# A change to a kernel

A Trainium2 kernel in raw Bass. Each change is traced through the code before it is run; then its result is given, and at the end why.

## The inputs

The reference program's inputs, by name, type and shape:

~~~text
L0_attn_hidden_states: float32 [8, 512, 128]
L0_attn_Wq: float32 [128, 128]
L0_attn_bq: float32 [128]
L0_attn_Wk: float32 [128, 128]
L0_attn_bk: float32 [128]
L0_attn_Wv: float32 [128, 128]
L0_attn_bv: float32 [128]
L0_attn_Wo: float32 [128, 128]
L0_attn_bo: float32 [128]
L0_attn_lambda_q1: float32 [16]
L0_attn_lambda_k1: float32 [16]
L0_attn_lambda_q2: float32 [16]
L0_attn_lambda_k2: float32 [16]
L0_attn_ln_w: float32 [128]
L0_attn_ln_b: float32 [128]
L0_ffn_W1: float32 [8, 128, 512]
L0_ffn_b1: float32 [8, 512]
L0_ffn_W2: float32 [8, 512, 128]
L0_ffn_b2: float32 [8, 128]
~~~

## The kernel

This version passes the check below. Parts that the changes do not touch are left out, as marked.

~~~python
import concourse.bass as bass
from concourse import mybir
from contextlib import ExitStack
F32 = mybir.dt.float32
BF16 = mybir.dt.bfloat16
I32 = mybir.dt.int32
ALU = mybir.AluOpType
ACT = mybir.ActivationFunctionType
AX = mybir.AxisListType
P = 128
B, S, D = 8, 512, 128
HEADS, HD = 8, 16
HALF = HEADS // 2
C = S // P
NT = B * C
EXP = 8
FF = 4 * D
FC = FF // P
FT = NT + (EXP * (P - 1)) // P
LAM_INIT = 0.8
OUT_SCALE = 1.0 - LAM_INIT
EPS = 1e-5
SCALE = 1.0 / HD ** 0.5
PARTS = 3
Q_PART = [0, 1, 2, 0, 1, 0]
K_PART = [0, 0, 0, 1, 1, 2]
MAX_ROW = len(Q_PART) * HD
KROWS = MAX_ROW + PARTS
VW = 32
STK = 3
PR = 8
T_B2, T_W1, T_B1 = 0, D, D + FF
TW = D + FF + FC
LAG = 24
LN_GROUPS = ((0, 1), (1, 4), (4, 8))
POOL_NORM = (6, 7)
STATS_AT = (-60, -59, -58, -57, -55, -54, -52, -50)
SHIFT_AT = (-58.5, -56.5, -49)
NORM_AT = (-58, -56, -55.8, -55.6, -48.5, -48.4, -48.6, -48.3)
FOLD_QK_AT = -61
QKV_AT = (-57.9, 4, 40, 72, 104, 136, 168, 200)
FIRST_PROJECT = (-49.6, -49.5)
FIRST_SPLIT = (-49.4, -49.3)
FIRST_STACK = (-49.2, -49.1, -48.9, -48.8)
ROUTE_AT = (-47, -46, -40.5)
TOKENS_AT = -45
ROWS_AT = (-44, -43, -43.9, -42.9)
POOL_ROWS = (2, 3)
INVERT_AT = -40
W2_AT = -48.35
B1_AT = -49.45
TABLE_AT = -40.2
FFN_FIRST = 6.0
FFN_PACE = 5.3
H1, D0, D1 = 1.01, 3.3, 3.85
TT = 1.5
EXP_OFF, PV_OFF = 0.2, 3.5
GATHER_PACE = 3.9
Z_SLACK = 4
FOLD_AT = 9
GATE_STEPS = 4
POOL_FINISH = (5, 6)
DVE_FINISH = tuple(b for b in range(B) if b not in POOL_FINISH)
FINISH_AT = (8.1, 8.2, 12.1, 12.2, 14.5, 8.1, 8.2, 18)
ROW_GROUPS = 4
RING = 3
WB = 3
XS = 3
def schedule():
    steps = []
    def at(time, *step):
        steps.append((time, len(steps), step))
    for b in range(B):
        at(STATS_AT[b], "stats", b)
        at(NORM_AT[b], "norm", b)
        at(NORM_AT[b] + 0.01, "store_xn", b)
        qkv = QKV_AT[b]
        at(qkv, "transpose_x", b)
# ... lines 79 to 111 left out
    for q in range(ROW_GROUPS):
        at(ROWS_AT[q], "rows", q)
    at(INVERT_AT, "invert")
    t = FFN_FIRST
    for f in range(FT):
        at(t - 6, "load_tile", f)
        at(t - TT, "turn_tile", f)
        at(t, "hidden", f, 0)
        at(t + H1, "hidden", f, 1)
        at(t + D0, "down_first", f)
        at(t + D1, "down", f)
        at(t + D1 + 0.5, "store_tile", f)
        t += FFN_PACE
    at(t + 1, "reload_x")
    for b in range(B):
        at(t + 2 + GATHER_PACE * b, "gather", b)
    last = 32 * B + LAG
    at(last + 4.5, "gate")
    for b in range(B):
        at(last + FINISH_AT[b], "finish", b)
    return [s for _, _, s in sorted(steps)]
def gated_attention_moe(nc, x, wq, bq, wk, bk, wv, bv, wo, bo, lq1, lk1, lq2, lk2,
                        ln_w, ln_b, w1, b1, w2, b2, out):
    steps = schedule()
    uses, fills = {}, {}
    for s in steps:
        if s == ("route", 1) or s[0] in ("invert", "transpose_x", "project", "values", "turn_max", "turn_o", "turn_z",
                                         "project_o", "bias_o", "b1", "turn_tile", "down_first", "hidden"):
            uses[s] = len(set(uses.values()))
        elif s[0] == "down":
            uses[s] = uses[("down_first", s[1])]
        if s in uses and s[0] != "down_first":
            fills[s] = len(fills) + 1
    x_v = x.rearrange("b (p c) d -> b p c d", c=C)
    out_v = out.rearrange("b (p c) d -> b p c d", c=C)
    xn_rows = nc.dram_tensor("xn_rows", (NT * P, D), F32, kind="Internal").ap()
    sorted_y = nc.dram_tensor("sorted_y", (FT * P, D), F32, kind="Internal").ap()
    ctx = ExitStack()
    with ctx:
        def sb(name, shape, dt=F32):
            return ctx.enter_context(nc.sbuf_tensor(name, shape, dt))
        def bank(name):
            return ctx.enter_context(nc.psum_tensor(name, [P, 512], F32))
        def sem(name):
            return ctx.enter_context(nc.semaphore(name))
        ident = sb("ident", [P, P])
        before = sb("before", [P, P])
        ones = sb("ones", [P, P])
        iota_bf = sb("iota_bf", [P, P], BF16)
        row_of = sb("row_of", [P, 1])
        iota = sb("iota", [P, 40])
        neg_half = sb("neg_half", [P, NT])
        wq_sb = sb("wq_sb", [P, D])
# ... lines 165 to 186 left out
        yg = xn
# ... lines 188 to 225 left out
        tiles_of = sb("tiles_of", [P, EXP])
        tile_end = sb("tile_end", [P, EXP])
        tile_base = sb("tile_base", [P, EXP])
        base = sb("base", [P, EXP])
        slot_f = sb("slot_f", [P, NT])
        slot = sb("slot", [P, NT], I32)
        texp_f = sb("texp_f", [P, FT])
        texp = sb("texp", [P, FT], I32)
        inverse = sb("inverse", [P, FT], I32)
        inverse_f = sb("inverse_f", [P, FT])
        xs = sb("xs", [P, XS, D])
        xsT = sb("xsT", [P, 2, P])
        pair = sb("pair", [P, WB, 2 * TW])
        x_again = table[:, 0:NT * D].rearrange("p (t d) -> p t d", d=D)
        hT = sb("hT", [P, 2, 2 * FC, P])
        work = hT[:, :, :, :].rearrange("p a k n -> p (a k n)")
        cmp = work[:, 0:512]
        onehot = work[:, 512:768].rearrange("p (e t) -> p e t", e=EXP)
        seen = work[:, 768:1024].rearrange("p (e t) -> p e t", e=EXP)
        zeros = work[:, 1024:1024 + EXP * NT]
        in_tile = work[:, 1280:1280 + NT * FT // 2].bitcast(BF16).rearrange("p (t f) -> p t f", f=FT)
        slot_row_i = work[:, 1904:1904 + NT].bitcast(I32)
        slot_tile_i = work[:, 1936:1936 + NT].bitcast(I32)
        slot_row = work[:, 1968:1968 + NT]
        slot_tile = work[:, 2000:2000 + NT]
        iota_i = work[:, 1280:1280 + P].bitcast(I32)
        row_of_i = work[:, 1408:1409].bitcast(I32)
        flat_pair = pair[:, :, :].rearrange("p a w -> p (a w)")
        at_row = flat_pair[:, 0:NT * P // 2].bitcast(BF16).rearrange("p (t r) -> p t r", r=P)
        token = (flat_pair[:, NT * P // 2:NT * P // 2 + NT * FT].bitcast(BF16)
                 .rearrange("p (t k f) -> p t k f", k=2, f=FT))
        y_sb = sb("y_sb", [P, 2, D])
        score_bank = [bank("score0"), bank("score1")]
        exp_bank = [bank("exp0"), bank("exp1")]
        pv_bank = bank("pv_bank")
        ring = [bank(f"ring{i}") for i in range(RING)]
        consts_ready = sem("consts_ready")
        iota_ready = sem("iota_ready")
        dve_consts = sem("dve_consts")
        small_loaded = sem("small_loaded")
        expert_loaded = sem("expert_loaded")
# ... lines 267 to 307 left out
        zT_ready = sem("zT_ready")
        s_ready = sem("s_ready")
        xn_stored = sem("xn_stored")
        slots_ready = sem("slots_ready")
        at_row_ready = sem("at_row_ready")
        pool_row_ready = sem("pool_row_ready")
        token_ready = sem("token_ready")
        slots_split = sem("slots_split")
        inverse_ready = sem("inverse_ready")
        count_ready = sem("count_ready")
        seen_ready = sem("seen_ready")
        texp_ready = sem("texp_ready")
        tile_loaded = [sem(f"tile_loaded{i}") for i in range(XS)]
        pair_loaded = [sem(f"pair_loaded{i}") for i in range(WB)]
        xsT_ready = sem("xsT_ready")
        hid_ready = [sem(f"hid_ready{j}") for j in range(2)]
        y_ready = sem("y_ready")
        y_stored = [sem(f"y_stored{i}") for i in range(2)]
        gathered = [sem(f"gathered{b}") for b in range(B)]
        gate_ready = sem("gate_ready")
        out_ready = sem("out_ready")
        pool_out_ready = sem("pool_out_ready")
        out_stored = sem("out_stored")
        dve_chain = sem("dve_chain")
        pool_chain = sem("pool_chain")
        act_chain = sem("act_chain")
        block = ctx.enter_context(nc.Block())
        def row(ap):
            return ap.rearrange("(a n) -> a n", a=1)
        SMALL = 6
        def finish(eng, ops, b, link):
            eng.wait_ge(gate_ready, b * GATE_STEPS // B + 1)
            eng.wait_ge(x_reloaded[b], 16)
            eng.wait_ge(s_ready, b + 1)
            tok = slice(C * b, C * b + C)
            link(ops.tensor_tensor(s_sb[:, tok, :], s_sb[:, tok, :], yg[:, tok, :], ALU.mult))
            return ops.tensor_tensor(s_sb[:, tok, :], s_sb[:, tok, :], x_again[:, tok, :], ALU.add)
        def find_rows(eng, ops, q):
            eng.wait_ge(slots_split, 1)
            for t in range(NT // ROW_GROUPS * q, NT // ROW_GROUPS * (q + 1)):
                last = ops.tensor_scalar(at_row[:, t, :], iota_bf[:, :], slot_row[:, t:t + 1], None, ALU.is_equal)
            return last
        @block.sync
        def _(sp):
            def load_x(b):
                sp.dma_start(xin[:, C * b:C * b + C, :], x_v[b]).then_inc(x_loaded[b], 16)
# ... lines 354 to 362 left out
            sp.dma_start(tab[:, 0:EXP, T_B2:T_B2 + D],
                         b2.unsqueeze(0).to_broadcast([P, EXP, D])).then_inc(expert_loaded, 16)
            sp.dma_start(tab[:, EXP, T_B2:T_B2 + D], b2[0:1].to_broadcast([P, D])).then_inc(expert_loaded, 16)
            sp.dma_start(wv_sb[:, :], wv).then_inc(small_loaded, 16)
            sp.dma_start(bv_sb[:, :], row(bv).to_broadcast([P, D])).then_inc(small_loaded, 16)
            sp.dma_start(wo_sb[:, :], wo).then_inc(small_loaded, 16)
            sp.dma_start(bo_sb[:, :], row(bo).to_broadcast([P, D])).then_inc(small_loaded, 16)
            sp.dma_start(lnw_sb[:, :], ln_w.rearrange("(p a) -> p a", a=1)).then_inc(small_loaded, 16)
            sp.dma_start(lnb_sb[:, :], ln_b.rearrange("(p a) -> p a", a=1)).then_inc(small_loaded, 16)
            def stack(queue, b, j):
                i, half = divmod(j, 2)
                dst, order = ((qs, Q_PART), (ks, K_PART))[i]
                for blk in range(3 * half, 3 * half + 3):
                    queue.dma_start(dst[blk * HD:(blk + 1) * HD, b % STK, :, :],
                                    parts[:, i, order[blk], :]).then_inc(stacked[b % STK], 16)
            for s in steps:
                kind = s[0]
                if kind == "stack":
                    b, j = s[1:]
                    sp.wait_ge(low_ready, 2 * b + j // 2 + 1)
                    if b >= STK:
                        sp.wait_ge(exp_done, 32 * (b - STK + 1))
                    stack(sp, b, j)
                elif kind == "store_xn":
                    b = s[1]
                    sp.wait_ge(xn_ready[b], 1)
                    sp.dma_start(xn_rows.rearrange("(p t) d -> p t d", t=NT)[:, C * b:C * b + C, :],
                                 xn[:, C * b:C * b + C, :]).then_inc(xn_stored, 16)
                elif kind == "ones":
                    sp.wait_ge(dve_consts, 1)
                    for slot_b in range(STK):
                        sp.dma_start(ks[MAX_ROW:KROWS, slot_b, :, :],
                                     ones_bf[:, :].unsqueeze(1).to_broadcast([PARTS, HEADS, S])).then_inc(ones_stacked, 16)
                elif kind == "load_w2":
                    for e in range(EXP):
                        sp.dma_start(w2_tab[:, e, :, :],
                                     w2[e].rearrange("(c p) n -> p c n", p=P)).then_inc(w2_loaded, 16)
                    sp.dma_start(w2_tab[:, EXP, :, :],
                                 w2[0].rearrange("(c p) n -> p c n", p=P)).then_inc(w2_loaded, 16)
                elif kind == "turn_max":
# ... lines 403 to 407 left out
                elif kind == "load_tile":
                    f = s[1]
                    if f == 0:
                        sp.wait_ge(texp_ready, 1)
                        sp.wait_ge(inverse_ready, 1)
                        sp.wait_ge(table_ready, 1)
                        sp.wait_ge(b1_ready, 1)
                    if f >= WB:
                        sp.wait_ge(y_ready, f - WB + 1)
                    e = sp.value_load(texp[0:1, f:f + 1], min_val=0, max_val=EXP - 1)
                    sp.dma_start(pair[:, f % WB, :], table[:, bass.ds(e * TW, 2 * TW)]).then_inc(pair_loaded[f % WB], 16)
                elif kind == "store_tile":
                    f = s[1]
                    sp.wait_ge(y_ready, f + 1)
                    sp.dma_start(sorted_y[f * P:(f + 1) * P, :], y_sb[:, f % 2, :]).then_inc(y_stored[f % 2], 16)
                elif kind == "reload_x":
                    for i in range(WB):
                        sp.wait_ge(pair_loaded[i], 16 * len(range(i, FT, WB)))
                    for b in range(B):
                        sp.dma_start(x_again[:, C * b:C * b + C, :], x_v[b]).then_inc(x_reloaded[b], 16)
                elif kind == "finish":
                    b = s[1]
                    if b in POOL_FINISH:
                        sp.wait_ge(pool_out_ready, POOL_FINISH.index(b) + 1)
# ... lines 432 to 436 left out
        def _(pool):
            chain = [0]
            def link(ins):
                chain[0] += 1
                ins.then_inc(pool_chain, 1)
                pool.wait_ge(pool_chain, chain[0])
            g = nc.gpsimd
            link(g.memset(ident[:, :], 0.0))
# ... lines 445 to 456 left out
            for s in steps:
                kind = s[0]
                if kind == "shift":
                    first, end = LN_GROUPS[s[1]]
                    tok = slice(C * first, C * end)
                    pool.wait_ge(stats_ready, end)
                    link(g.tensor_scalar(var_eps[:, tok], mv[:, tok, 1], EPS, None, ALU.add))
                    g.tensor_tensor(rstd[:, tok], var_eps[:, tok], neg_half[:, 0:C * (end - first)],
                                    ALU.pow).then_inc(rstd_ready, 1)
                elif kind == "norm" and s[1] in POOL_NORM:
                    b = s[1]
                    pool.wait_ge(shift_ready, 1 + [b >= end for _, end in LN_GROUPS].index(False))
                    for t in range(C * b, C * b + C):
                        last = g.tensor_scalar(xn[:, t, :], xin[:, t, :], rstd[:, t:t + 1], shift[:, t:t + 1],
                                               ALU.mult, ALU.add)
                    last.then_inc(xn_ready[b], 1)
                elif kind == "rows" and s[1] in POOL_ROWS:
                    find_rows(pool, g, s[1]).then_inc(pool_row_ready, 1)
                elif kind == "table":
                    pool.wait_ge(expert_loaded, 16 * 5)
                    tab = table[:, :].rearrange("p (e w) -> p e w", e=EXP + 1)
                    g.tensor_tensor(tab[:, 0:EXP, T_B2:T_B2 + D], tab[:, 0:EXP, T_B2:T_B2 + D],
                                    tab[:, 1:EXP + 1, T_B2:T_B2 + D], ALU.add).then_inc(table_ready, 1)
                elif kind == "load_tile":
                    f = s[1]
                    if f == 0:
                        pool.wait_ge(inverse_ready, 1)
                        pool.wait_ge(xn_stored, 16 * B)
                    if f >= XS:
                        pool.wait_ge(xsT_ready, f - XS + 1)
                    pool.indirect_dma_start(
                        xs[:, f % XS, :], None, xn_rows,
                        bass.IndirectOffsetOnAxis(ap=inverse[:, f:f + 1], axis=0)).then_inc(tile_loaded[f % XS], 16)
                elif kind == "split" and s[1] == 0:
                    i = s[2]
                    pool.wait_ge(mid_ready, i + 1)
                    g.tensor_tensor(parts[:, i, 2, :], rest[:, i, :], parts[:, i, 1, :],
                                    ALU.subtract).then_inc(low_ready, 1)
                elif kind == "split" and s[1] >= 2:
                    b, i = s[1:]
                    n = 2 * b + i
                    pool.wait_ge(rest_ready, n + 1)
                    if b >= 1:
                        pool.wait_ge(stacked[(b - 1) % STK], 12 * 16 * ((b - 1) // STK + 1))
                    g.tensor_copy(parts[:, i, 1, :], rest[:, i, :]).then_inc(mid_ready, 1)
                    pool.wait_ge(mid_ready, n + 1)
                    g.tensor_tensor(parts[:, i, 2, :], rest[:, i, :], parts[:, i, 1, :],
                                    ALU.subtract).then_inc(low_ready, 1)
                elif kind == "norm_o":
                    b = s[1]
                    pool.wait_ge(stats_o_ready, b + 1)
                    if b >= 1:
                        pool.wait_ge(z_ready, b)
                    link(g.tensor_scalar(var_eps_o[:, :], mv_o[:, :, 1], EPS, None, ALU.add))
                    link(g.tensor_tensor(rstd_o[:, :], var_eps_o[:, :], neg_half[:, 0:C], ALU.pow))
                    link(g.tensor_scalar(shift_o[:, :], mv_o[:, :, 0], -1.0, None, ALU.mult))
                    g.tensor_tensor(shift_o[:, :], shift_o[:, :], rstd_o[:, :], ALU.mult).then_inc(rstd_o_ready, 1)
                elif kind == "finish" and s[1] in POOL_FINISH:
                    finish(pool, g, s[1], link).then_inc(pool_out_ready, 1)
                elif kind == "gather":
                    if s[1] == 0:
                        for i in range(2):
                            pool.wait_ge(y_stored[i], 16 * len(range(i, FT, 2)))
                        pool.wait_ge(slots_ready, 1)
                    for t in range(C * s[1], C * s[1] + C):
                        pool.indirect_dma_start(
                            yg[:, t, :], None, sorted_y,
                            bass.IndirectOffsetOnAxis(ap=slot[:, t:t + 1], axis=0)).then_inc(gathered[t // C], 16)
        @block.scalar
        def _(act):
            a = nc.scalar
            act.dma_start(wq_sb[:, :], wq).then_inc(qk_loaded, 16)
            act.dma_start(wk_sb[:, :], wk).then_inc(qk_loaded, 16)
            for i, vec in enumerate((bq, bk)):
                act.dma_start(qk_bias[:, i:i + 1], vec.rearrange("(h d) -> d h", d=HD),
                              allow_slow_non_contiguous=True).then_inc(qk_loaded, 16)
            act.dma_start(lams[:, 0, :], row(lq1).to_broadcast([P, HD])).then_inc(lam_dots, 16)
            act.dma_start(lams[:, 1, :], row(lq2).to_broadcast([P, HD])).then_inc(lam_dots, 16)
            act.dma_start(lams[:, 2, :], row(lk1).to_broadcast([P, HD])).then_inc(lam_dots, 16)
            act.dma_start(lams[:, 3, :], row(lk2).to_broadcast([P, HD])).then_inc(lam_dots, 16)
            act.dma_start(b1_rows[:, :], b1.rearrange("e (c p) -> (e c) p", p=P)).then_inc(b1_loaded, 16)
            for s in steps:
                kind = s[0]
                shared = ring[uses[s] % RING] if s in uses else None
                if kind == "fold_qk":
                    act.wait_ge(qk_loaded, 16 * 4)
                    for i, w in enumerate((wq_sb, wk_sb)):
                        last = a.activation(wqk[:, i, :].rearrange("p (d h) -> p h d", d=HD),
                                            w[:, :].rearrange("p (h d) -> p h d", d=HD), ACT.Copy)
                    last.then_inc(qk_folded, 1)
                elif kind == "transpose_x" and s[1] == 0:
                    act.wait_ge(shared_filled, fills[s])
                    a.activation(xT[:, 0, :], shared[:, :], ACT.Copy).then_inc(xT_ready, 1)
                elif kind == "norm" and s[1] not in POOL_NORM:
                    b = s[1]
                    act.wait_ge(shift_ready, 1 + [b >= end for _, end in LN_GROUPS].index(False))
                    for t in range(C * b, C * b + C):
                        last = a.activation(xn[:, t, :], xin[:, t, :], ACT.Identity,
                                            bias=shift[:, t:t + 1], scale=rstd[:, t:t + 1])
                    last.then_inc(xn_ready[b], 1)
                elif kind == "fold":
                    act.wait_ge(lam_dots, 65)
                    a.activation(lam_exp[:, :], lam_dot[:, :], ACT.Exp).then_inc(lam_exps, 1)
                elif kind == "project":
                    b, i = s[1:]
                    act.wait_ge(shared_filled, fills[s])
                    if b == 0:
                        act.wait_ge(qk_loaded, 16 * 4)
                    if b >= 1:
                        act.wait_ge(stacked[(b - 1) % STK], 12 * 16 * ((b - 1) // STK + 1))
                    a.activation(parts[:, i, 0, :], shared[:, :], ACT.Identity,
                                 bias=qk_bias[:, i:i + 1]).then_inc(high_ready, 1)
                elif kind == "split" and s[1] < 2:
                    b, i = s[1:]
                    act.wait_ge(rest_ready, 2 * b + i + 1)
                    a.activation(parts[:, i, 1, :], rest[:, i, :], ACT.Copy).then_inc(mid_ready, 1)
                elif kind == "exp":
                    n = s[1]
                    act.wait_ge(exp_filled, n + 1)
                    if n >= PR:
                        act.wait_ge(pv_done, (n - PR) // 4 + 1)
                    a.activation(probs[:, n % PR, :], exp_bank[n % 2][:, :], ACT.Exp,
                                 scale=SCALE).then_inc(exp_done, 1)
                elif kind == "copy_o":
                    grp = s[1]
                    act.wait_ge(pv_done, 4 * grp + 4)
                    if grp >= 2:
                        act.wait_ge(shared_filled, fills[("turn_o", grp - 2)])
                    a.activation(oT[:, grp % 2, :], pv_bank[:, :], ACT.Copy).then_inc(o_copied, 1)
                elif kind == "turn_z":
                    act.wait_ge(shared_filled, fills[s])
                    if s[1] >= 1:
                        act.wait_ge(s_ready, s[1])
                    a.activation(zT[:, :], shared[:, :], ACT.Copy).then_inc(zT_ready, 1)
                elif kind == "hidden" and s[2] == 0:
                    f = s[1]
                    act.wait_ge(shared_filled, fills[s])
                    if f >= 2:
                        act.wait_ge(shared_filled, fills[("down", f - 2)])
                    for c in range(FC):
                        last = a.activation(hT[:, f % 2, c, :], shared[:, c * P:(c + 1) * P], ACT.Relu,
                                            bias=pair[:, f % WB, T_B1 + c:T_B1 + c + 1])
                    last.then_inc(hid_ready[0], 1)
                elif kind == "gate":
                    for b in range(B):
                        act.wait_ge(gathered[b], 16 * C)
                    for q in range(GATE_STEPS):
                        part = yg[:, NT // GATE_STEPS * q:NT // GATE_STEPS * (q + 1), :]
                        a.activation(part, part, ACT.Silu, scale=0.5).then_inc(gate_ready, 1)
        @block.vector
        def _(dve):
            v = nc.vector
            chain = [0]
            def link(ins):
                chain[0] += 1
                ins.then_inc(dve_chain, 1)
                dve.wait_ge(dve_chain, chain[0])
            v.memset(ones_bf[:, :], 1.0)
            v.memset(zeros, 0.0)
            link(v.memset(va[:, :, :, :, HD:VW], 0.0))
            v.memset(va[:, :, :, :, HD:HD + 1], 1.0).then_inc(dve_consts, 1)
            def fold():
                dve.wait_ge(lam_dots, 64)
                link(v.tensor_tensor(lam_prod[:, :, :], lams[:, 0:2, :], lams[:, 2:4, :], ALU.mult))
                v.tensor_reduce(lam_dot[:, :], lam_prod[:, :, :], AX.X, ALU.add).then_inc(lam_dots, 1)
                dve.wait_ge(lam_exps, 1)
                link(v.tensor_tensor(neg_lam[:, :], lam_exp[:, 1:2], lam_exp[:, 0:1], ALU.subtract))
                link(v.tensor_scalar(neg_lam[:, :], neg_lam[:, :], -LAM_INIT, None, ALU.add))
                dve.wait_ge(small_loaded, 16 * SMALL)
                w = HALF * HD
# ... lines 627 to 631 left out
                v.tensor_scalar(lnb_wide[:, :], ones[:, :], lnb_sb[:, 0:1], OUT_SCALE,
                                ALU.mult, ALU.mult).then_inc(folded, 1)
            def count_groups():
                dve.wait_ge(iota_ready, 1)
                two = cmp[:, 0:2 * NT].rearrange("p (t k) -> p t k", k=2)
                link(v.tensor_tensor(two, xin[:, :, 0:2], rstd[:, :].unsqueeze(2).to_broadcast([P, NT, 2]), ALU.mult))
                link(v.tensor_tensor(two, two, shift[:, :].unsqueeze(2).to_broadcast([P, NT, 2]), ALU.add))
                link(v.tensor_tensor(v01[:, :], two[:, :, 0], two[:, :, 1], ALU.add))
                link(v.scalar_tensor_tensor(v_abs[:, :], v01[:, :], -1.0, v01[:, :], ALU.mult, ALU.max))
                c3 = cmp[:, 0:NT * 15].rearrange("p (t k) -> p t k", k=15)
                link(v.tensor_tensor(c3, v_abs[:, :].unsqueeze(2).to_broadcast([P, NT, 15]),
                                     iota[:, 1:16].unsqueeze(1).to_broadcast([P, NT, 15]), ALU.is_ge))
                link(v.tensor_reduce(n_abs[:, :], c3, AX.X, ALU.add))
                link(v.tensor_scalar(sign[:, :], v01[:, :], 0.0, 2.0, ALU.is_ge, ALU.mult))
                link(v.scalar_tensor_tensor(h[:, :], sign[:, :], -1.0, n_abs[:, :], ALU.add, ALU.mult))
                v.tensor_scalar(wrap[:, 0, :], h[:, :], 0.0, 8.0, ALU.is_lt, ALU.mult)
                v.tensor_scalar(wrap[:, 1, :], h[:, :], -8.0, 8.0, ALU.is_lt, ALU.mult)
                link(v.tensor_scalar(wrap[:, 2, :], h[:, :], 8.0, -8.0, ALU.is_ge, ALU.mult))
                for i in range(3):
                    link(v.tensor_tensor(h[:, :], h[:, :], wrap[:, i, :], ALU.add))
                link(v.tensor_tensor(onehot[:, :, :], h[:, :].unsqueeze(1).to_broadcast([P, EXP, NT]),
                                     iota[:, 0:EXP].unsqueeze(2).to_broadcast([P, EXP, NT]), ALU.is_equal))
                v.tensor_reduce(count[:, :], onehot[:, :, :], AX.X, ALU.add).then_inc(count_ready, 1)
                flat = work[:, 768:1024]
                link(v.tensor_tensor_scan(flat, work[:, 512:768], zeros,
                                          0.0, ALU.add, ALU.add))
                v.tensor_tensor(seen[:, :, :], seen[:, :, :], onehot[:, :, :], ALU.subtract).then_inc(seen_ready, 1)
            def make_slots(fill, shared):
# ... lines 660 to 662 left out
                link(v.tensor_tensor(c2, tile_base[:, :].unsqueeze(2).to_broadcast([P, EXP, NT]),
                                     iota[:, 0:NT].unsqueeze(1).to_broadcast([P, EXP, NT]), ALU.is_gt))
                link(v.tensor_reduce(tiles_of[:, :], c2, AX.X, ALU.add))
                link(v.tensor_tensor_scan(tile_end[:, :], tiles_of[:, :], zeros[:, 0:EXP], 0.0, ALU.add, ALU.add))
                link(v.tensor_tensor(tile_base[:, :], tile_end[:, :], tiles_of[:, :], ALU.subtract))
                v.scalar_tensor_tensor(base[:, :], tile_base[:, :], float(P), shared[:, 0:EXP],
                                       ALU.mult, ALU.add).then_inc(counts_read, 1)
                dve.wait_ge(counts_read, 1)
                dve.wait_ge(seen_ready, 1)
                link(v.tensor_tensor(base[:, :], base[:, :], seen[:, :, 0], ALU.subtract))
                link(v.tensor_tensor(seen[:, :, :], seen[:, :, :],
                                     base[:, :].unsqueeze(2).to_broadcast([P, EXP, NT]), ALU.add))
                link(v.tensor_tensor(seen[:, :, :], seen[:, :, :], onehot[:, :, :], ALU.mult))
                link(v.tensor_reduce(slot_f[:, :], seen[:, :, :].rearrange("p e t -> p t e"), AX.X, ALU.add))
                v.tensor_copy(slot[:, :], slot_f[:, :]).then_inc(slots_ready, 1)
                dve.wait_ge(slots_ready, 1)
                v.tensor_scalar(slot_row_i, slot[:, :], P - 1, None, ALU.bitwise_and)
                link(v.tensor_scalar(slot_tile_i, slot[:, :], 7, None, ALU.logical_shift_right))
                v.tensor_copy(slot_row, slot_row_i)
                v.tensor_copy(slot_tile, slot_tile_i).then_inc(slots_split, 1)
            def find_tokens():
                dve.wait_ge(slots_split, 1)
                link(v.tensor_tensor(in_tile, slot_tile.unsqueeze(2).to_broadcast([P, NT, FT]),
                                     iota[:, 0:FT].unsqueeze(1).to_broadcast([P, NT, FT]), ALU.is_equal))
                v.tensor_tensor(token[:, :, 0, :], in_tile,
                                iota[:, 0:NT].unsqueeze(2).to_broadcast([P, NT, FT]), ALU.mult)
                v.tensor_scalar(token[:, :, 1, :], in_tile, row_of[:, 0:1], None, ALU.mult).then_inc(token_ready, 1)
            def tile_experts():
                c1 = cmp[:, 0:FT * (EXP - 1)].rearrange("p (f e) -> p f e", e=EXP - 1)
                link(v.tensor_tensor(c1, iota[:, 0:FT].unsqueeze(2).to_broadcast([P, FT, EXP - 1]),
                                     tile_base[:, 1:EXP].unsqueeze(1).to_broadcast([P, FT, EXP - 1]), ALU.is_ge))
                link(v.tensor_reduce(texp_f[:, :], c1, AX.X, ALU.add))
                v.tensor_copy(texp[:, :], texp_f[:, :]).then_inc(texp_ready, 1)
            for s in steps:
                kind = s[0]
                shared = ring[uses[s] % RING] if s in uses else None
                if kind == "stats":
                    b = s[1]
# ... lines 701 to 709 left out
                elif kind == "shift":
# ... lines 711 to 715 left out
                    v.scalar_tensor_tensor(shift[:, tok], mv[:, tok, 0], -1.0, rstd[:, tok],
                                           ALU.mult, ALU.mult).then_inc(shift_ready, 1)
                elif kind == "transpose_x" and s[1] >= 1:
                    b = s[1]
# ... lines 720 to 723 left out
                elif kind == "project":
# ... lines 725 to 728 left out
                    v.scalar_tensor_tensor(rest[:, i, :], shared[:, :], qk_bias[:, i:i + 1], parts[:, i, 0, :],
                                           ALU.add, ALU.subtract).then_inc(rest_ready, 1)
                elif kind == "split" and s[1] == 1:
                    b, i = s[1:]
# ... lines 733 to 735 left out
                elif kind == "values":
# ... lines 737 to 741 left out
                    v.tensor_tensor(va[:, b % 2, :, :, 0:HD],
                                    shared[:, 0:C * w].rearrange("p (c i d) -> p c i d", c=C, d=HD),
                                    bv_eff[:, :].rearrange("p (i d) -> p i d", d=HD).unsqueeze(1)
                                    .to_broadcast([P, C, HALF, HD]), ALU.add).then_inc(va_ready, 1)
                elif kind == "score":
                    n = s[1]
# ... lines 748 to 771 left out
                elif kind == "b1":
# ... lines 773 to 775 left out
                    v.tensor_copy(tab[:, 0:EXP, T_B1:T_B1 + FC], rows)
                    v.tensor_copy(tab[:, EXP, T_B1:T_B1 + FC], rows[:, 0, :]).then_inc(b1_ready, 1)
                elif kind == "turn_o":
                    grp = s[1]
# ... lines 780 to 787 left out
                    v.tensor_tensor(attn[:, b % 2, :, g2 * HALF * HD:(g2 + 1) * HALF * HD]
                                    .rearrange("p c (i d) -> p c i d", d=HD), o4[:, :, :, 0:HD],
                                    inv_sum[:, :].rearrange("p (c i) -> p c i", c=C).unsqueeze(3)
                                    .to_broadcast([P, C, HALF, HD]), ALU.mult).then_inc(attn_ready, 1)
                elif kind == "norm_o":
                    b = s[1]
# ... lines 794 to 802 left out
                elif kind == "scale_o":
# ... lines 804 to 807 left out
                    for c in range(C):
                        last = v.tensor_scalar(z[:, c, :], attn[:, b % 2, c, :], rstd_o[:, c:c + 1],
                                               shift_o[:, c:c + 1], ALU.mult, ALU.add)
                    last.then_inc(z_ready, 1)
                elif kind == "project_o":
# ... lines 813 to 817 left out
                    v.tensor_tensor(s_sb[:, C * b:C * b + C, :], shared[:, :].rearrange("p (c n) -> p c n", c=C),
                                    bo_eff[:, :].unsqueeze(1).to_broadcast([P, C, D]), ALU.add).then_inc(s_ready, 1)
                elif kind == "fold":
                    fold()
                elif kind == "bias_o":
                    dve.wait_ge(shared_filled, fills[s])
                    v.tensor_tensor(bo_eff[:, :], shared[:, 0:D], bo_sb[:, :], ALU.add).then_inc(bias_ready, 1)
                elif kind == "tokens":
                    find_tokens()
                elif kind == "rows" and s[1] not in POOL_ROWS:
                    find_rows(dve, v, s[1]).then_inc(at_row_ready, 1)
                elif kind == "invert":
                    dve.wait_ge(shared_filled, fills[s])
                    link(v.tensor_reduce(inverse_f[:, :], shared[:, 0:2 * FT].rearrange("p (k f) -> p f k", k=2),
                                         AX.X, ALU.add))
                    v.tensor_copy(inverse[:, :], inverse_f[:, :]).then_inc(inverse_ready, 1)
                elif kind == "route":
                    if s[1] == 0:
                        count_groups()
                    elif s[1] == 1:
                        make_slots(fills[s], shared)
                    else:
                        tile_experts()
                elif kind == "turn_tile":
                    f = s[1]
                    dve.wait_ge(shared_filled, fills[s])
# ... lines 844 to 846 left out
                elif kind == "hidden" and s[2] == 1:
# ... lines 848 to 850 left out
                        dve.wait_ge(shared_filled, fills[("down", f - 2)])
                    for c in range(FC):
                        last = v.tensor_scalar(hT[:, f % 2, FC + c, :], shared[:, c * P:(c + 1) * P],
                                               pair[:, f % WB, TW + T_B1 + c:TW + T_B1 + c + 1], 0.0,
                                               ALU.add, ALU.max)
                    last.then_inc(hid_ready[1], 1)
                elif kind == "down":
                    f = s[1]
                    dve.wait_ge(shared_filled, fills[s])
                    if f >= 2:
                        dve.wait_ge(y_stored[f % 2], 16 * (f // 2))
                    v.tensor_tensor(y_sb[:, f % 2, :], shared[:, 0:D], pair[:, f % WB, T_B2:T_B2 + D],
                                    ALU.add).then_inc(y_ready, 1)
                elif kind == "finish" and s[1] in DVE_FINISH:
                    finish(dve, v, s[1], link).then_inc(out_ready, 1)
        @block.tensor
        def _(pe):
            t = nc.tensor
            def free(use):
                if use >= RING:
                    pe.wait_ge(*reader[use - RING])
# ... lines 872 to 892 left out
            for s in steps:
# ... lines 894 to 1015 left out
                elif kind == "hidden":
                    f, j = s[1:]
                    if j == 0:
                        pe.wait_ge(pair_loaded[f % WB], 16 * (f // WB + 1))
                        pe.wait_ge(xsT_ready, f + 1)
                    free(uses[s])
# ... lines 1022 to 1042 left out
_INS = ["L0_attn_hidden_states", "L0_attn_Wq", "L0_attn_bq", "L0_attn_Wk", "L0_attn_bk", "L0_attn_Wv", "L0_attn_bv",
        "L0_attn_Wo", "L0_attn_bo", "L0_attn_lambda_q1", "L0_attn_lambda_k1", "L0_attn_lambda_q2",
        "L0_attn_lambda_k2", "L0_attn_ln_w", "L0_attn_ln_b", "L0_ffn_W1", "L0_ffn_b1", "L0_ffn_W2", "L0_ffn_b2"]
_OUTS = [((8, 512, 128), "float32")]
def kernel(**inputs):
# ... lines 1048 to 1053 left out
    for name in _INS:
        a = _np.ascontiguousarray(inputs[name])
        arrays[f"in_{name}_dram"] = a
        args.append(nc.dram_tensor(f"in_{name}_dram", a.shape, _mybir.dt.from_np(a.dtype), kind="ExternalInput").ap())
    for i, (shape, dtype) in enumerate(_OUTS):
        dt = _mybir.dt.from_np(_np.dtype(dtype))
        args.append(nc.dram_tensor(f"out_{i}_dram", shape, dt, kind="ExternalOutput").ap())
# ... lines 1061 to 1064 left out
~~~

## The check

Each version is built for the chip and then run in the instruction-level simulator with its race detector on. The run must end, and the outputs must be finite and agree with the reference within bounds. A version can fail by a data race, a semaphore race, a deadlock, NaN or inf, wrong values, a read of memory that it has not written, or a refusal by the build. The simulator fills memory that was never written with NaN and refuses most reads of bytes that still belong to an earlier tile. The race detector takes semaphore waits and drains, with what follows from them, as order. Queue order serves between TensorE's matmuls and transposes, except in the row-tile case below; on another engine it does not order a compute instruction's write after an earlier compute instruction's read, whatever the distance. It also counts as data races, when nothing orders them, two engines on one PSUM bank and 32-partition quadrant, reads included; two matmuls from different row tiles of one tiling mode into one bank and quadrant; and two Pool instructions in which different Q7 cores both read or both write the same 16 partitions, the cores being counted from each operand's start partition. A wait on an engine's compute instruction covers its earlier compute instructions. Most reads of SBUF or PSUM bytes last written under another tensor's name are refused, padding included.

## Change 1, to the kernel above

~~~diff
--- before.py
+++ after.py
@@ -51,11 +51,10 @@
 B1_AT = -49.45
 TABLE_AT = -40.2
 FFN_FIRST = 6.0
-FFN_PACE = 5.3
+FFN_PACE = 6.2
 H1, D0, D1 = 1.01, 3.3, 3.85
 TT = 1.5
 EXP_OFF, PV_OFF = 0.2, 3.5
-GATHER_PACE = 3.9
 Z_SLACK = 4
 FOLD_AT = 9
 GATE_STEPS = 4
@@ -66,6 +65,7 @@
 RING = 3
 WB = 3
 XS = 3
+YB = 2
 def schedule():
     steps = []
     def at(time, *step):
@@ -123,8 +123,7 @@
         at(t + D1 + 0.5, "store_tile", f)
         t += FFN_PACE
     at(t + 1, "reload_x")
-    for b in range(B):
-        at(t + 2 + GATHER_PACE * b, "gather", b)
+    at(t + 2, "load_y")
     last = 32 * B + LAG
     at(last + 4.5, "gate")
     for b in range(B):
@@ -144,8 +143,8 @@
             fills[s] = len(fills) + 1
     x_v = x.rearrange("b (p c) d -> b p c d", c=C)
     out_v = out.rearrange("b (p c) d -> b p c d", c=C)
-    xn_rows = nc.dram_tensor("xn_rows", (NT * P, D), F32, kind="Internal").ap()
-    sorted_y = nc.dram_tensor("sorted_y", (FT * P, D), F32, kind="Internal").ap()
+    xn_rows = nc.dram_tensor("xn_rows", (NT * P + 1, D), F32, kind="Internal").ap()
+    y_rows = nc.dram_tensor("y_rows", (NT * P + 1, D), F32, kind="Internal").ap()
     ctx = ExitStack()
     with ctx:
         def sb(name, shape, dt=F32):
@@ -236,6 +235,7 @@
         xs = sb("xs", [P, XS, D])
         xsT = sb("xsT", [P, 2, P])
         pair = sb("pair", [P, WB, 2 * TW])
+        by_token = [rows[1:NT * P + 1, :].rearrange("(p t) d -> p t d", t=NT) for rows in (xn_rows, y_rows)]
         x_again = table[:, 0:NT * D].rearrange("p (t d) -> p t d", d=D)
         hT = sb("hT", [P, 2, 2 * FC, P])
         work = hT[:, :, :, :].rearrange("p a k n -> p (a k n)")
@@ -254,7 +254,7 @@
         at_row = flat_pair[:, 0:NT * P // 2].bitcast(BF16).rearrange("p (t r) -> p t r", r=P)
         token = (flat_pair[:, NT * P // 2:NT * P // 2 + NT * FT].bitcast(BF16)
                  .rearrange("p (t k f) -> p t k f", k=2, f=FT))
-        y_sb = sb("y_sb", [P, 2, D])
+        y_sb = sb("y_sb", [P, YB, D])
         score_bank = [bank("score0"), bank("score1")]
         exp_bank = [bank("exp0"), bank("exp1")]
         pv_bank = bank("pv_bank")
@@ -322,8 +322,8 @@
         xsT_ready = sem("xsT_ready")
         hid_ready = [sem(f"hid_ready{j}") for j in range(2)]
         y_ready = sem("y_ready")
-        y_stored = [sem(f"y_stored{i}") for i in range(2)]
-        gathered = [sem(f"gathered{b}") for b in range(B)]
+        y_stored = [sem(f"y_stored{i}") for i in range(YB)]
+        y_loaded = [sem(f"y_loaded{b}") for b in range(B)]
         gate_ready = sem("gate_ready")
         out_ready = sem("out_ready")
         pool_out_ready = sem("pool_out_ready")
@@ -386,10 +386,11 @@
                 elif kind == "store_xn":
                     b = s[1]
                     sp.wait_ge(xn_ready[b], 1)
-                    sp.dma_start(xn_rows.rearrange("(p t) d -> p t d", t=NT)[:, C * b:C * b + C, :],
+                    sp.dma_start(by_token[0][:, C * b:C * b + C, :],
                                  xn[:, C * b:C * b + C, :]).then_inc(xn_stored, 16)
                 elif kind == "ones":
                     sp.wait_ge(dve_consts, 1)
+                    sp.dma_start(xn_rows[0:1, :], zeros[0:1, 0:D]).then_inc(xn_stored, 16)
                     for slot_b in range(STK):
                         sp.dma_start(ks[MAX_ROW:KROWS, slot_b, :, :],
                                      ones_bf[:, :].unsqueeze(1).to_broadcast([PARTS, HEADS, S])).then_inc(ones_stacked, 16)
@@ -416,10 +417,11 @@
                         sp.wait_ge(y_ready, f - WB + 1)
                     e = sp.value_load(texp[0:1, f:f + 1], min_val=0, max_val=EXP - 1)
                     sp.dma_start(pair[:, f % WB, :], table[:, bass.ds(e * TW, 2 * TW)]).then_inc(pair_loaded[f % WB], 16)
-                elif kind == "store_tile":
-                    f = s[1]
-                    sp.wait_ge(y_ready, f + 1)
-                    sp.dma_start(sorted_y[f * P:(f + 1) * P, :], y_sb[:, f % 2, :]).then_inc(y_stored[f % 2], 16)
+                elif kind == "load_y":
+                    for i in range(YB):
+                        sp.wait_ge(y_stored[i], 16 * len(range(i, FT, YB)))
+                    for b in range(B):
+                        sp.dma_start(yg[:, C * b:C * b + C, :], by_token[1][:, C * b:C * b + C, :]).then_inc(y_loaded[b], 16)
                 elif kind == "reload_x":
                     for i in range(WB):
                         sp.wait_ge(pair_loaded[i], 16 * len(range(i, FT, WB)))
@@ -481,7 +483,7 @@
                     f = s[1]
                     if f == 0:
                         pool.wait_ge(inverse_ready, 1)
-                        pool.wait_ge(xn_stored, 16 * B)
+                        pool.wait_ge(xn_stored, 16 * (B + 1))
                     if f >= XS:
                         pool.wait_ge(xsT_ready, f - XS + 1)
                     pool.indirect_dma_start(
@@ -513,15 +515,12 @@
                     g.tensor_tensor(shift_o[:, :], shift_o[:, :], rstd_o[:, :], ALU.mult).then_inc(rstd_o_ready, 1)
                 elif kind == "finish" and s[1] in POOL_FINISH:
                     finish(pool, g, s[1], link).then_inc(pool_out_ready, 1)
-                elif kind == "gather":
-                    if s[1] == 0:
-                        for i in range(2):
-                            pool.wait_ge(y_stored[i], 16 * len(range(i, FT, 2)))
-                        pool.wait_ge(slots_ready, 1)
-                    for t in range(C * s[1], C * s[1] + C):
-                        pool.indirect_dma_start(
-                            yg[:, t, :], None, sorted_y,
-                            bass.IndirectOffsetOnAxis(ap=slot[:, t:t + 1], axis=0)).then_inc(gathered[t // C], 16)
+                elif kind == "store_tile":
+                    f = s[1]
+                    pool.wait_ge(y_ready, f + 1)
+                    pool.indirect_dma_start(
+                        y_rows, bass.IndirectOffsetOnAxis(ap=inverse[:, f:f + 1], axis=0),
+                        y_sb[:, f % YB, :], None).then_inc(y_stored[f % YB], 16)
         @block.scalar
         def _(act):
             a = nc.scalar
@@ -599,7 +598,7 @@
                     last.then_inc(hid_ready[0], 1)
                 elif kind == "gate":
                     for b in range(B):
-                        act.wait_ge(gathered[b], 16 * C)
+                        act.wait_ge(y_loaded[b], 16)
                     for q in range(GATE_STEPS):
                         part = yg[:, NT // GATE_STEPS * q:NT // GATE_STEPS * (q + 1), :]
                         a.activation(part, part, ACT.Silu, scale=0.5).then_inc(gate_ready, 1)
@@ -685,7 +684,7 @@
                 link(v.tensor_tensor(in_tile, slot_tile.unsqueeze(2).to_broadcast([P, NT, FT]),
                                      iota[:, 0:FT].unsqueeze(1).to_broadcast([P, NT, FT]), ALU.is_equal))
                 v.tensor_tensor(token[:, :, 0, :], in_tile,
-                                iota[:, 0:NT].unsqueeze(2).to_broadcast([P, NT, FT]), ALU.mult)
+                                iota[:, 1:NT + 1].unsqueeze(2).to_broadcast([P, NT, FT]), ALU.mult)
                 v.tensor_scalar(token[:, :, 1, :], in_tile, row_of[:, 0:1], None, ALU.mult).then_inc(token_ready, 1)
             def tile_experts():
                 c1 = cmp[:, 0:FT * (EXP - 1)].rearrange("p (f e) -> p f e", e=EXP - 1)
@@ -857,9 +856,9 @@
                 elif kind == "down":
                     f = s[1]
                     dve.wait_ge(shared_filled, fills[s])
-                    if f >= 2:
-                        dve.wait_ge(y_stored[f % 2], 16 * (f // 2))
-                    v.tensor_tensor(y_sb[:, f % 2, :], shared[:, 0:D], pair[:, f % WB, T_B2:T_B2 + D],
+                    if f >= YB:
+                        dve.wait_ge(y_stored[f % YB], 16 * (f // YB))
+                    v.tensor_tensor(y_sb[:, f % YB, :], shared[:, 0:D], pair[:, f % WB, T_B2:T_B2 + D],
                                     ALU.add).then_inc(y_ready, 1)
                 elif kind == "finish" and s[1] in DVE_FINISH:
                     finish(dve, v, s[1], link).then_inc(out_ready, 1)
~~~

### Trace

1. The diff, hunk by hunk.
   - Constants: `FFN_PACE` goes from 5.3 to 6.2, `GATHER_PACE` goes away, and `YB = 2` is new.
   - `schedule`: eight `gather` steps become one `load_y` at t + 2.
   - DRAM: `xn_rows` gains one row (4097). `sorted_y` (39*128 rows) becomes `y_rows` (4097 rows).
   - `by_token`: views of rows 1..4096 of both tensors.
   - `y_sb` is sized by `YB`; `y_stored` has `YB` semaphores; `gathered` becomes `y_loaded`.
   - SP: `store_xn` uses the view, `ones` also stores a zero row, `store_tile` is removed and `load_y` added.
   - Pool: the `xn_stored` target becomes 16*9, the gathers go, and an indirect scatter `store_tile` is added.
   - ACT: the gate waits on `y_loaded`.
   - DVE: the token index starts at 1; `down` uses `YB`.

2. Indices. `iota[:, 1:NT + 1]` is columns 1..32 of a 40-column tile, so it is in bounds. `token[:, :, 0, :]` now holds t+1, at most 32, exact in BF16. The stored view is `"(p t) d -> p t d"`, so token (p, t) sits at row 1 + 32p + t, at most 1 + 4064 + 31 = 4096. Both tensors have 4097 rows. `row_of` is filled on left-out lines, but its use in the passing index fits 32p. A slot with no token matches nothing, so its sums give `inverse` = 0. Every real token has a row of its own; every empty slot now names row 0.

3. Zero row. Does SP read `zeros` before it is written, or after reuse? DVE issues `v.memset(zeros, 0.0)`, then a linked memset and a wait, then the memset that raises `dve_consts`. SP does `sp.wait_ge(dve_consts, 1)` first. A wait on a later DVE instruction covers earlier ones. `zeros` is columns 1024..1279 of `work`, a view of `hT`. The first hidden writes come after `xsT_ready`, which needs the gathers, which need `xn_stored` at 144, which includes this DMA. The read is finished by then. A [1, 128] F32 to F32 copy is legal on SP.

4. `xn_stored`. Increments are eight `store_xn` and one zero row: 9*16 = 144. Pool waits for 144, the full total, so no subset can satisfy it. Empty slots gather row 0, finite zeros. Closed.

5. Scatter operands. The call order is out, out_offset, in, in_offset, as the old gather used it. The offset is an I32 column of `inverse`, and source and destination are F32. It is issued from Pool, where the Trainium skill's DMA page places indirect transfers. Pool already waited for `inverse_ready` at `load_tile` 0, time 0, and the first scatter is at 6 + 3.85 + 0.5 = 10.35. The removed `slots_ready` wait went with reads of `slot` that are gone.

6. `y_sb` slots. For f=0 and f=1 there is no wait. For f=2 DVE waits `y_stored[0]` >= 16, the end of scatter 0. For f=20 it waits `y_stored[0]` >= 160, the end of scatter 18. For f=38 it waits `y_stored[0]` >= 304, 19 scatters, the last being 36. Scatter f waits `y_ready` >= f+1. So source slots are not overwritten early, and each semaphore has one transfer in flight.

7. Destination rows. What orders scatter f against scatter f+1 in `y_rows`? Pool issues f, then for f+1 only `pool.wait_ge(y_ready, f + 2)`. That increment comes from `down` f+1, which waited for `y_stored` of f-1, not of f. Other chains: `load_tile` waits `xsT_ready`, and none of the printed waits on Pool, DVE or SP between the two names scatter f's completion; `y_stored` is otherwise waited on only in `load_y`. With two semaphores, scatters f and f+1 may both be in flight. Queue order does not help: the Trainium skill (DMA: Bandwidth & Descriptors) says two DMAs on one engine or queue are not ordered, and that the completion semaphore is the ordering available.

8. Do the two share bytes? Real rows are distinct, row 0 is not. There are 4096 tokens in 39 tiles of 128, 4992 slots, so 896 empty slots always exist. Each expert uses ceil(n/128) tiles. If the remainders are spread, about 35 or 36 tiles hold tokens, so tiles 36, 37 and 38 are wholly empty and all their indices are 0. Scatters 36 and 37, and 37 and 38, then both write row 0 with nothing between. A small input-dependent case with few adjacent padded tiles could avoid this, but 896 empty slots with at most 127 per expert tail make it unlikely. If the detector counts an indirect write as the whole of `y_rows`, any adjacent pair meets.

9. The old kernel stored tile f to its own 128 rows, so two stores in flight were disjoint there. The change turns padding into a shared destination while keeping two stores in flight. Within one scatter the repeated row 0 is also covered by the skill page's warning: one writer's data lands. Row 0 of `y_rows` is never loaded, as `by_token[1]` begins at row 1, so no output value depends on it.

10. `load_y`. SP waits 16*20 on `y_stored[0]` and 16*19 on `y_stored[1]`, all 39 scatters. Rows 1..4096 are then all written. It overwrites `xn` through `yg`; the last `down` on PE (step 245.45) comes after `transpose_x` 7 (step 200), and the stores of `xn` ended before `load_tile` 0. ACT waits for all eight `y_loaded` at 16, each raised by one DMA. Closed.

11. Pace. t ends at 6 + 39*6.2 = 247.8, so `load_y` sits at 249.8, after the last scatter at 245.95, and the gate at 284.5. Does any SP step wait backwards? `load_y` waits only on earlier steps, and `reload_x` at 248.8 on loads issued earlier. Scatter f-2 precedes `down` f in the steps. The ring's `reader` table and some step times are left out, so a ring stall under the new pace cannot be fully excluded, but `uses` and `fills` are recomputed from the same list.

12. Weighing. Reads, counts, bounds and slot reuse close. The open finding is consecutive scatters writing DRAM row 0 (step 8) with no completion wait between them. It is harmless to values, yet it is two unordered writes to the same memory, which the check counts. A ring stall is only a remote possibility. Forecast: a data race on `y_rows`, first met between adjacent padded tiles, or already between the first scatters if the detector takes the whole tensor.

Verdict before the run: it fails with a data race (chance of passing: 23 in 100).

### Result

The version failed with a data race.

~~~text
RaceCondition: Single-core race (core 0)
WRITE(y_rows) without proper synchronization with prior op WRITE(y_rows) that updates y_stored0 to 208, but this WRITE only waited on y_stored0 >= 192. Both are SDMA packets (numbered per (queue, engine) ring, over the whole run, in the order their producers registered them): prior is packets on SWDGE queue 0 (qPoolDynamic) engines 0,1,2,3,4,5,6,7,8,9,10,11,12,13,14,15 (#50 on engine 0); current is packets on SWDGE queue 0 (qPoolDynamic) engines 6,7,8,9,10,11,12,13,14,15 (#52 on engine 0): the two DMAs spray these bytes over their engines differently (or the simulator does not know which engin [cut]
Prior Instruction I-1318 :  PL DMACopy out=[dt.float32@y_rows_set:[[128, 4097], [1, 128]]] in=[dt.float32@y_sb_set:[[256, 128], [1, 128]], dt.int32@inverse_set+24:[[39, 128], [1, 1]], R[Pool_last_index_1316]] queue=qPoolDynamic mode=Copy oob_is_err=True cce_op=AluOpType.bypass single_packet=False ant_dge_precooked=False  update:S[y_stored0]+=16
Current Instruction I-1335 :  PL DMACopy out=[dt.float32@y_rows_set:[[128, 4097], [1, 128]]] in=[dt.float32@y_sb_set+128:[[256, 128], [1, 128]], dt.int32@inverse_set+25:[[39, 128], [1, 1]], R[Pool_last_index_1333]] queue=qPoolDynamic mode=Copy oob_is_err=True cce_op=AluOpType.bypass single_packet=False ant_dge_precooked=False  update:S[y_stored1]+=16
~~~

## Trying a fix

Steps 7 and 8 found it. `inverse_set+24` and `+25` make these scatters 24 and 25, both reaching row 0 of `y_rows`. Scatter 24 raises `y_stored0` to 208 (16*13), while 25 inherits only 192 from `down` 24. Pool must wait for the previous scatter.

~~~diff
--- before.py
+++ after.py
@@ -519,4 +519,6 @@
                     f = s[1]
                     pool.wait_ge(y_ready, f + 1)
+                    if f >= 1:
+                        pool.wait_ge(y_stored[(f - 1) % YB], 16 * ((f - 1) // YB + 1))
                     pool.indirect_dma_start(
                         y_rows, bass.IndirectOffsetOnAxis(ap=inverse[:, f:f + 1], axis=0),
~~~

Scatter 25 now waits for `y_stored[0]` >= 208, and every scatter likewise follows its predecessor's full completion. The next increment of the awaited semaphore is issued later on Pool, so the count is safe. Scatter f - 1 needs only `y_ready` >= f, so no waiting cycle appears. What remains is a fault the race hid, such as an objection to repeated row 0 inside one scatter, or one in `load_y`. Both look unlikely. Chance of passing: 87 in 100.

The patched version passed the check.

The pass bears the cause out: with each scatter held for the one before, no second fault showed. It was not run on a chip. That both reach row 0 is inferred from the code. "Scatter f - 1 needs only `y_ready` >= f" is false: from f = 2 it also waits for scatter f - 2, which still closes no cycle. The patch cures the fault but gives up all scatter overlap, also between full tiles, which share no row. `YB = 1` would also order the scatters.

## Why change 1 failed

The check's rule decides: two scatters that write the same memory need a semaphore wait or drain between them. The Trainium skill's DMA page agrees that sharing a queue does not supply that order. Before the change, each tile's own 128 rows of `sorted_y` made it unnecessary.

By the code, a chip's output would not be harmed: the row that the empty slots share is never read. Not run on a chip.

The trace in hindsight. The forecast was right. Steps 7 and 8 decided it, and both hold. Recounted, 4992 - 4096 = 896, 16*19 = 304 and 6 + 39*6.2 = 247.8 all hold.

Step 8 guessed the remainders when it named scatters 36 to 38; the report came at 24 and 25. At least 32 tiles must hold tokens, so tile 24 is likely partly filled, a case that step mentions only in passing. The doubt in steps 8 and 12, whether any adjacent pair meets, is settled: the report does not come at the first scatters. The ring stall doubted in step 11 rested on the left-out `reader` table; the patched version ran to the end without one.

To carry over. When a store to disjoint rows becomes an indirect scatter, work out which row the padding slots name, and check whether two scatters in flight can both name it without a completion wait between them, even if nothing reads that row.
